# A change to a kernel

A Trainium2 kernel in Tile for eight cores. Each change is traced through the code before it is run; then its result is given, and at the end why.

## The inputs

From the reference program:

~~~python
kernel_name = 'mk_adaln_d1_jaxref_r8_b2a806'
~~~

The reference program's inputs, by name, type and shape, before any split over the cores:

~~~text
L0_attn_hidden_states: bfloat16 [2, 512, 512]
L0_attn_Wq: bfloat16 [512, 4096]
L0_attn_bq: bfloat16 [4096]
L0_attn_Wk: bfloat16 [512, 1024]
L0_attn_bk: bfloat16 [1024]
L0_attn_Wv: bfloat16 [512, 1024]
L0_attn_bv: bfloat16 [1024]
L0_attn_Wo: bfloat16 [4096, 512]
L0_attn_bo: bfloat16 [512]
L0_ffn_gate_w: bfloat16 [8, 512]
L0_ffn_base_w: bfloat16 [512, 512]
L0_ffn_base_b: bfloat16 [512]
L0_ffn_lora_A: bfloat16 [8, 16, 512]
L0_ffn_lora_B: bfloat16 [8, 512, 16]
L0_c: bfloat16 [2, 512]
L0_wmod: bfloat16 [512, 3072]
~~~

## The kernel

This version passes the check below.

~~~python
import contextlib
import numpy as np
import ml_dtypes
import concourse.bass as bass
import concourse.tile as tile
from concourse import mybir
from concourse.libnrt import (
    PhysicalAddress,
    get_dma_mask_from_physical,
    logical_to_physical_core_id,
)
BF = mybir.dt.bfloat16
F32 = mybir.dt.float32
ACTF = mybir.ActivationFunctionType
ALU = mybir.AluOpType
AX = mybir.AxisListType
ENG = mybir.EngineType
EPS = 1e-5
NH = 8
QS = 128.0 ** -0.5
BIG = 3.0e38
def input_shard_spec():
    hd = ("core_b", "hbm")
    return {
        "L0_attn_hidden_states": ("core_a", None, None),
        "L0_c": ("core_a", None),
        "L0_attn_Wq": (None, hd),
        "L0_attn_bq": (hd,),
        "L0_attn_Wk": (None, hd),
        "L0_attn_bk": (hd,),
        "L0_attn_Wv": (None, hd),
        "L0_attn_bv": (hd,),
        "L0_attn_Wo": (hd, None),
    }
def _tables():
    half = 64
    inv = 1.0 / 10000.0 ** (np.arange(half, dtype=np.float32) / half)
    ang = np.arange(512, dtype=np.float32)[None, :] * inv[:, None].astype(np.float32)
    c, s = np.cos(ang), np.sin(ang)
    bf = ml_dtypes.bfloat16
    ident = np.eye(128, dtype=np.float32)
    mask = np.where(np.arange(128)[None, :] <= np.arange(128)[:, None], 0.0, 1e30)
    cs = np.concatenate([np.concatenate([c, c]), np.concatenate([s, -s])], axis=1)
    mk = np.concatenate([np.zeros((128, 384)), mask], axis=1)
    return ident.astype(bf), cs.astype(bf), mk.astype(bf)
def kernel(tc, ins, outs):
    nc = tc.nc
    x, out = ins["L0_attn_hidden_states"], outs[0]
    ident_np, cs_np, mask_np = _tables()
    ident_d = nc.inline_tensor(ident_np, name="ident_d")
    cs_d = nc.inline_tensor(cs_np, name="cs_d")
    mask_d = nc.inline_tensor(mask_np, name="mask_d")
    with contextlib.ExitStack() as st:
        cst = st.enter_context(tc.sbuf_pool(name="cst", bufs=1))
        wk = st.enter_context(tc.sbuf_pool(name="wk", bufs=3))
        pw = st.enter_context(tc.sbuf_pool(name="pw", bufs=4))
        sm = st.enter_context(tc.sbuf_pool(name="sm", bufs=4))
        pss = st.enter_context(tc.psum_pool(name="pss", bufs=4))
        psa = st.enter_context(tc.psum_pool(name="psa", bufs=1))
        tpb = psa.tile([128, 2, 512], BF, name="tpb")
        cpb = psa.tile([128, 2, 256], F32, name="cpb")
        acc = [psa.tile([128, 2, 256], F32, name=f"acc{n}") for n in range(2)]
        tcount = [0]
        def tp_half():
            tcount[0] += 1
            return tpb[:, tcount[0] % 2, :]
        pid = nc.sync.partition_id()
        xt = cst.tile([128, 4, 512], BF, name="xt")
        xi = x[0].rearrange("(i p) d -> p i d", p=128)
        c_rows = cst.tile([4, 128], BF, name="c_rows")
        ident = cst.tile([128, 128], BF, name="ident")
        wm1 = cst.tile([128, 4, 1024], BF, name="wm1")
        cs = cst.tile([128, 1024], BF, name="cs")
        maskt = cst.tile([128, 512], BF, name="maskt")
        wkt = cst.tile([128, 4, 256], BF, name="wkt")
        wqt = cst.tile([128, 4, 1024], BF, name="wqt")
        wvt = cst.tile([128, 4, 256], BF, name="wvt")
        b_rows = cst.tile([20, 128], BF, name="b_rows")
        wmod_v = ins["L0_wmod"].rearrange("(k p) n -> p k n", p=128)
        wq_v = ins["L0_attn_Wq"].rearrange("(k p) n -> p k n", p=128)
        nc.sync.dma_start(out=c_rows[:], in_=ins["L0_c"][0].rearrange("(k p) -> k p", p=128))
        nc.scalar.dma_start(out=ident[:], in_=ident_d[:, :])
        nc.sync.dma_start(out=xt[:, 0, :], in_=xi[:, 0])
        nc.scalar.dma_start(out=xt[:, 1, :], in_=xi[:, 1])
        nc.sync.dma_start(out=xt[:, 2:4, :], in_=xi[:, 2:4])
        nc.scalar.dma_start(out=wm1[:, :, 0:512], in_=wmod_v[:, :, 0:512])
        nc.sync.dma_start(out=wm1[:, :, 512:1024], in_=wmod_v[:, :, 512:1024])
        nc.sync.dma_start(out=wkt[:], in_=ins["L0_attn_Wk"].rearrange("(k p) n -> p k n", p=128))
        nc.sync.dma_start(out=wqt[:, :, 0:256], in_=wq_v[:, :, 0:256])
        nc.sync.dma_start(out=cs[:], in_=cs_d[:, :])
        nc.sync.dma_start(out=wvt[:], in_=ins["L0_attn_Wv"].rearrange("(k p) n -> p k n", p=128))
        for name, lo, n in (("L0_attn_bq", 0, 8), ("L0_attn_bk", 8, 2), ("L0_attn_bv", 10, 2),
                            ("L0_attn_bo", 12, 4), ("L0_ffn_base_b", 16, 4)):
            nc.gpsimd.dma_start(out=b_rows[lo:lo + n, :], in_=ins[name].rearrange("(k p) -> k p", p=128))
        nc.gpsimd.dma_start(out=maskt[:], in_=mask_d[:, :])
        nc.sync.dma_start(out=wqt[:, :, 256:1024], in_=wq_v[:, :, 256:1024])
        wot = cst.tile([128, 8, 512], BF, name="wot")
        nc.sync.dma_start(out=wot[:], in_=ins["L0_attn_Wo"].rearrange("(h p) n -> p h n", p=128))
        wm2 = cst.tile([128, 4, 2048], BF, name="wm2")
        nc.sync.dma_start(out=wm2[:], in_=wmod_v[:, :, 1024:3072])
        bw = cst.tile([128, 4, 512], BF, name="bw")
        nc.sync.dma_start(out=bw[:], in_=ins["L0_ffn_base_w"].rearrange("(o p) d -> p o d", p=128))
        la = cst.tile([128, 512], BF, name="la")
        nc.sync.dma_start(out=la[:], in_=ins["L0_ffn_lora_A"].rearrange("e r d -> (e r) d"))
        gw = cst.tile([8, 512], BF, name="gw")
        nc.sync.dma_start(out=gw[:], in_=ins["L0_ffn_gate_w"][:, :])
        lb = cst.tile([128, 4, 8, 16], BF, name="lb")
        for o in range(4):
            nc.sync.dma_start(out=lb[:, o], in_=ins["L0_ffn_lora_B"].rearrange("e (o p) r -> p o e r", p=128)[:, o])
        xo = cst.tile([128, 512], BF, name="xo")
        for g in range(2):
            nc.sync.dma_start(out=xo[g * 64:(g + 1) * 64, :],
                              in_=x[0, bass.ds((pid % 4) * 64 + (256 if g == 0 else 0), 64), :])
        C, S = cs[:, 0:512], cs[:, 512:1024]
        epst = cst.tile([128, 1], F32, name="epst")
        nc.vector.memset(epst[:], EPS)
        oneb = cst.tile([128, 128], BF, name="oneb")
        nc.vector.memset(oneb[:], 1.0 / 512.0)
        nc.scalar.preload_act_table_set("natural_log_exp_and_others")
        tx = [cst.tile([128, 4, 4, 64], BF, name=f"tx{g}") for g in range(2)]
        rx = [cst.tile([128, 4, 4, 64], BF, name=f"rx{g}") for g in range(2)]
        ysend = [cst.tile([64, 512], BF, name=f"ysend{g}") for g in range(2)]
        yall = [cst.tile([64, 8, 512], BF, name=f"yall{g}") for g in range(2)]
        st.enter_context(tc.manual_schedule())
        mv = cst.tile([128, 4, 2], F32, name="mv")
        rs = cst.tile([128, 4], F32, name="rs")
        silT = cst.tile([128, 4], BF, name="silT")
        xn = cst.tile([128, 4, 512], BF, name="xn")
        hT = cst.tile([128, 4, 512], BF, name="hT")
        def stats(i):
            stt = sm.tile([128, 6], F32, name="stt")
            nc.vector.bn_stats(stt[:], xt[:, i, :])
            nc.vector.bn_aggr(mv[:, i, :], stt[:])
        def rstd(i):
            nc.scalar.activation(rs[:, i:i + 2], mv[:, i:i + 2, 1], ACTF.Ln, bias=epst[:])
            nc.scalar.activation(rs[:, i:i + 2], rs[:, i:i + 2], ACTF.Exp, scale=-0.5)
        def norm(i):
            nc.vector.tensor_scalar(xn[:, i, :], xt[:, i, :], mv[:, i, 0:1], rs[:, i:i + 1],
                                    ALU.subtract, ALU.mult)
        def warm(n):
            for _ in range(n):
                nc.tensor.matmul(cpb[:, 0, 0:128], lhsT=oneb[:], rhs=oneb[:], start=True, stop=True)
        hps = [pss.tile([128, 2, 512], BF, name="ps") for _ in range(2)]
        def xtrans(i):
            for k in range(4):
                nc.tensor.transpose(hps[k // 2][:, k % 2, i * 128:(i + 1) * 128],
                                    xn[:, i, k * 128:(k + 1) * 128], ident[:])
        warm(26)
        cT = tp_half()
        nc.tensor.transpose(cT[:, 0:4], c_rows[:], ident[0:4, 0:4])
        warm(16)
        e_c = sm.tile([128, 4], F32, name="e_c")
        nmr = cst.tile([128, 1], F32, name="nmr")
        nc.scalar.activation(e_c[:], cT[:, 0:4], ACTF.Exp, scale=-1.0)
        stats(0)
        stats(1)
        rstd(0)
        nc.vector.tensor_scalar_add(e_c[:], e_c[:], 1.0)
        nc.vector.reciprocal(e_c[:], e_c[:])
        nc.vector.tensor_tensor(silT[:], cT[:, 0:4], e_c[:], ALU.mult)
        stats(2)
        norm(0)
        xtrans(0)
        stats(3)
        rstd(2)
        norm(1)
        warm(4)
        xtrans(1)
        nc.vector.scalar_tensor_tensor(nmr[:], mv[:, 2, 0:1], -1.0, rs[:, 2:3], ALU.mult, ALU.mult)
        nc.scalar.activation(xn[:, 2, :], xt[:, 2, :], ACTF.Identity, bias=nmr[:], scale=rs[:, 2:3])
        norm(3)
        warm(4)
        mod_ps = pss.tile([128, 8], F32, name="ps")
        for j in range(8):
            for k in range(4):
                nc.tensor.matmul(mod_ps[:, j:j + 1], lhsT=wm1[:, k, j * 128:(j + 1) * 128],
                                 rhs=silT[:, k:k + 1], start=(k == 0), stop=(k == 3))
        xtrans(3)
        xtrans(2)
        warm(8)
        sa = cst.tile([128, 4], F32, name="sa")
        ca1 = cst.tile([128, 4], F32, name="ca1")
        nc.vector.tensor_copy(sa[:], mod_ps[:, 0:4])
        nc.vector.tensor_scalar_add(ca1[:], mod_ps[:, 4:8], 1.0)
        for k in range(4):
            tp = hps[k // 2][:, k % 2, :]
            if k % 2 == 0:
                nc.vector.tensor_scalar(hT[:, k, :], tp, ca1[:, k:k + 1], sa[:, k:k + 1], ALU.mult, ALU.add)
            else:
                nc.scalar.activation(hT[:, k, :], tp, ACTF.Identity, bias=sa[:, k:k + 1], scale=ca1[:, k:k + 1])
        bp = tp_half()
        nc.tensor.transpose(bp[:, 0:20], b_rows[:], ident[0:20, 0:20])
        bT = cst.tile([128, 20], F32, name="bT")
        nc.vector.tensor_copy(bT[:], bp[:, 0:20])
        bqs = cst.tile([128, 8], F32, name="bqs")
        nc.vector.tensor_scalar_mul(bqs[:], bT[:, 0:8], -QS)
        kr = cst.tile([128, 2, 512], BF, name="kr")
        qr = cst.tile([128, NH, 512], BF, name="qr")
        vt = cst.tile([128, 4, 256], BF, name="vt")
        def rope(dst, ps, bias, scale, fast=False):
            qb = wk.tile([128, 512], BF, name="qb")
            nc.scalar.activation(qb[:], ps, ACTF.Identity, bias=bias, scale=scale)
            t1 = wk.tile([128, 512], BF, name="t1")
            t2 = wk.tile([128, 512], BF, name="t2")
            e = nc.vector if fast else nc.gpsimd
            if not fast:
                e.tensor_tensor(t1[:], qb[:], C, ALU.mult)
            def rest():
                if fast:
                    e.tensor_tensor(t1[:], qb[:], C, ALU.mult)
                nc.vector.tensor_tensor(t2[0:64, :], qb[64:128, :], S[64:128, :], ALU.mult)
                nc.vector.tensor_tensor(t2[64:128, :], qb[0:64, :], S[0:64, :], ALU.mult)
                e.tensor_tensor(dst, t1[:], t2[:], ALU.add)
            return rest
        def proj(wt, col):
            ps = pss.tile([128, 512], F32, name="ps")
            for k in range(4):
                nc.tensor.matmul(ps[:], lhsT=wt[:, k, col:col + 128], rhs=hT[:, k, :],
                                 start=(k == 0), stop=(k == 3))
            return ps
        def proj_k(g, fast=False):
            ps = proj(wkt, g * 128)
            return rope(kr[:, g, :], ps[:], bT[:, 8 + g:9 + g], 1.0, fast)
        def proj_q(h, fast=False):
            ps = proj(wqt, h * 128)
            return rope(qr[:, h, :], ps[:], bqs[:, h:h + 1], -QS, fast)
        def proj_v(i2):
            ps = pss.tile([128, 512], F32, name="ps")
            for i in (2 * i2, 2 * i2 + 1):
                for k in range(4):
                    nc.tensor.matmul(ps[:, (i % 2) * 256:(i % 2 + 1) * 256],
                                     lhsT=hT[:, k, i * 128:(i + 1) * 128], rhs=wvt[:, k, :],
                                     start=(k == 0), stop=(k == 3))
            nc.scalar.copy(vt[:, 2 * i2:2 * i2 + 2, :].rearrange("p i n -> p (i n)"), ps[:])
        mdx = cst.tile([128, 16], F32, name="mdx")
        gb2 = cst.tile([128, 4], F32, name="gb2")
        gabo = cst.tile([128, 4], F32, name="gabo")
        gbb = cst.tile([128, 4], F32, name="gbb")
        bwT = cst.tile([128, 4, 512], BF, name="bwT")
        laT = cst.tile([128, 4, 128], BF, name="laT")
        gwT = cst.tile([128, 4, 8], BF, name="gwT")
        lbT = cst.tile([128, 512], BF, name="lbT")
        xr = cst.tile([128, 4, 128], F32, name="xr")
        xc = cst.tile([128, 4, 128], F32, name="xc")
        def mod2():
            mp = pss.tile([128, 16], F32, name="ps")
            for j in range(16):
                for k in range(4):
                    nc.tensor.matmul(mp[:, j:j + 1], lhsT=wm2[:, k, j * 128:(j + 1) * 128],
                                     rhs=silT[:, k:k + 1], start=(k == 0), stop=(k == 3))
            sg = sm.tile([128, 16], F32, name="sg")
            nc.vector.tensor_scalar(sg[:], mp[:], 0.0, 0.5, ALU.is_ge, ALU.subtract)
            nc.scalar.activation(mdx[:], mp[:], ACTF.Abs, scale=2.0)
            nc.vector.scalar_tensor_tensor(mdx[:], mdx[:], 0.5, sg[:], ALU.max, ALU.mult)
            nc.vector.tensor_copy(mdx[:, 4:8], mp[:, 4:8])
            nc.vector.tensor_scalar_add(mdx[:, 8:12], mp[:, 8:12], 1.0)
            nc.vector.tensor_scalar_mul(gb2[:], mdx[:, 12:16], 2.0)
            nc.vector.tensor_tensor(gabo[:], mdx[:, 0:4], bT[:, 12:16], ALU.mult)
            nc.vector.tensor_tensor(gbb[:], mdx[:, 12:16], bT[:, 16:20], ALU.mult)
        def gb_fold(o):
            nc.vector.tensor_scalar_mul(bw[:, o, :], bw[:, o, :], mdx[:, 12 + o:13 + o])
            lbo = lb[:, o].rearrange("p e r -> p (e r)")
            nc.vector.tensor_scalar_mul(lbo, lbo, gb2[:, o:o + 1])
        def const_bw(k):
            tp = tp_half()
            for o in range(4):
                nc.tensor.transpose(tp[:, o * 128:(o + 1) * 128], bw[:, o, k * 128:(k + 1) * 128], ident[:])
            nc.scalar.copy(bwT[:, k, :], tp)
        def const_lora():
            tp = tp_half()
            for k in range(4):
                nc.tensor.transpose(tp[:, k * 128:(k + 1) * 128], la[:, k * 128:(k + 1) * 128], ident[:])
            nc.vector.tensor_copy(laT[:].rearrange("p k e -> p (k e)"), tp)
            tp = tp_half()
            for k in range(4):
                nc.tensor.transpose(tp[:, k * 8:(k + 1) * 8], gw[:, k * 128:(k + 1) * 128], ident[0:8, 0:8])
            nc.vector.tensor_copy(gwT[:].rearrange("p k e -> p (k e)"), tp[:, 0:32])
        def const_lb():
            tp = tp_half()
            for o in range(4):
                nc.tensor.transpose(tp[:, o * 128:(o + 1) * 128], lb[:, o].rearrange("p e r -> p (e r)"), ident[:])
            nc.scalar.copy(lbT[:], tp)
        def const_x():
            tp = tp_half()
            for k in range(4):
                nc.tensor.transpose(tp[:, k * 128:(k + 1) * 128], xo[:, k * 128:(k + 1) * 128], ident[:])
            for k in range(4):
                nc.vector.tensor_scalar_add(xr[:, k, :], tp[:, k * 128:(k + 1) * 128], gabo[:, k:k + 1])
                nc.vector.tensor_scalar_add(xc[:, k, :], xr[:, k, :], gbb[:, k:k + 1])
        class Unit:
            def __init__(self, h, tiles, grp):
                self.h, self.tiles, self.grp = h, tiles, grp
            def scores(self):
                h, g = self.h, self.h // 4
                n = len(self.tiles)
                self.off = [0] * n
                for a in range(1, n):
                    self.off[a] = self.off[a - 1] + (self.tiles[a - 1] + 1) * 128
                self.tot = self.off[-1] + (self.tiles[-1] + 1) * 128
                self.nm = sm.tile([128, 2], F32, name="nm")
                self.ls = sm.tile([128, 2], F32, name="ls")
                self.pr = pw.tile([128, 512], BF, name="pr")
                self.sp = pss.tile([128, 512], F32, name="ps")
                for a, i in enumerate(self.tiles):
                    L = (i + 1) * 128
                    nc.tensor.matmul(self.sp[:, self.off[a]:self.off[a] + L],
                                     lhsT=qr[:, h, i * 128:(i + 1) * 128], rhs=kr[:, g, 0:L],
                                     start=True, stop=True)
            def softmax(self):
                for a, i in enumerate(self.tiles):
                    L = (i + 1) * 128
                    s = self.sp[:, self.off[a]:self.off[a] + L]
                    nc.vector.tensor_tensor_reduce(s, s, maskt[:, 512 - L:512], 1.0, BIG, ALU.add, ALU.min,
                                                   self.nm[:, a:a + 1])
                for a, i in enumerate(self.tiles):
                    L = (i + 1) * 128
                    o = self.off[a]
                    nc.scalar.activation(self.pr[:, o:o + L], self.sp[:, o:o + L], ACTF.Exp, scale=-1.0,
                                         bias=self.nm[:, a:a + 1], accum_out=self.ls[:, a:a + 1])
            def scale(self):
                n = len(self.tiles)
                nc.vector.reciprocal(self.ls[:, 0:n], self.ls[:, 0:n])
                for a, i in enumerate(self.tiles):
                    p = self.pr[:, self.off[a]:self.off[a] + (i + 1) * 128]
                    if i == 3:
                        nc.scalar.mul(p, p, self.ls[:, a:a + 1])
                    else:
                        nc.vector.tensor_scalar_mul(p, p, self.ls[:, a:a + 1])
            def transp(self):
                tp = tp_half()
                self.pt = pw.tile([128, 512], BF, name="pt")
                for j in range(self.tot // 128):
                    nc.tensor.transpose(tp[:, j * 128:(j + 1) * 128], self.pr[:, j * 128:(j + 1) * 128], ident[:])
                nc.vector.tensor_copy(self.pt[:, 0:self.tot], tp[:, 0:self.tot])
            def pv(self):
                h, g = self.h, self.h // 4
                cp = cpb[:, h % 2, :]
                for a, i in enumerate(self.tiles):
                    q0 = (i % 2) * 128
                    for j in range(i + 1):
                        p0 = self.off[a] + j * 128
                        nc.tensor.matmul(cp[:, q0:q0 + 128], lhsT=vt[:, j, g * 128:(g + 1) * 128],
                                         rhs=self.pt[:, p0:p0 + 128], start=(j == 0), stop=(j == i))
        ctx = {}
        def ctx_evac(h, grp):
            g = h // 4
            c = wk.tile([128, 256], BF, name="ctx")
            nc.scalar.activation(c[:], cpb[:, h % 2, :], ACTF.Identity, bias=bT[:, 10 + g:11 + g])
            ctx[h] = c
        def wo(h):
            for n in range(4):
                nc.tensor.matmul(acc[n // 2][:, n % 2, :], lhsT=wot[:, h, n * 128:(n + 1) * 128], rhs=ctx[h][:],
                                 start=(h == 0 and n % 2 == 0), stop=(h == NH - 1 and n % 2 == 1))
        def acc_evac(g):
            for n in range(4):
                src = acc[n // 2][:, n % 2, :].rearrange("p (j t) -> p j t", j=4)
                if n % 2 == 0:
                    nc.scalar.activation(tx[g][:, :, n, :], src, ACTF.Copy, scale=mdx[:, n:n + 1])
                else:
                    nc.vector.tensor_scalar_mul(tx[g][:, :, n, :], src, mdx[:, n:n + 1])
        with tc.collective(replica_groups=[list(range(8))], sems=4,
                           shared_outs=[r[:] for r in rx] + [y[:] for y in yall]) as cc:
            def arms():
                for arm in tc.SwitchCoreId([ENG.Pool]):
                    chip = arm.logical - arm.logical % 8
                    yield arm, arm.logical % 8, [
                        logical_to_physical_core_id(chip + r, arm.node_id_4) for r in range(8)]
            def dst_of(arm, phys, ap, sem):
                pa = PhysicalAddress.from_phys(phys, node_id=arm.node_id_4)
                return bass.Dst(ap, rid=pa.rid, pnc=pa.pnc, write_sem=sem.sem)
            def exchange(g):
                for arm, me, phys in arms():
                    b, s = me // 4, me % 4
                    cc.remote_dma_fused([
                        bass.RemoteDMATransfer(
                            dma_engine_mask=0xF << (4 * (s ^ j)), src=tx[g][:, j],
                            dst=dst_of(arm, phys[4 * b + j], rx[g][:, s], cc.sems[g]))
                        for j in range(4)])
                cc.wait_inc(cc.sems[g], 16, acquire=[rx[g][:]])
            def send_y(g):
                for arm, me, phys in arms():
                    if me:
                        cc.remote_dma_fused([bass.RemoteDMATransfer(
                            dma_engine_mask=get_dma_mask_from_physical(phys[me], phys[0]), src=ysend[g][:],
                            dst=dst_of(arm, phys[0], yall[g][:, me], cc.sems[2 + g]))])
            def wait_y(g):
                for arm, me, phys in arms():
                    if not me:
                        cc.wait_inc(cc.sems[2 + g], sum(
                            get_dma_mask_from_physical(phys[r], phys[0]).bit_count() for r in range(1, 8)),
                            acquire=[yall[g][:]])
            def chain(g):
                tok = slice(g * 64, (g + 1) * 64)
                xp = pss.tile([128, 4, 64], F32, name="ps")
                for s in range(4):
                    nc.tensor.matmul(xp[:].rearrange("p k t -> p (k t)"), lhsT=ident[:],
                                     rhs=rx[g][:, s].rearrange("p k t -> p (k t)"), start=(s == 0), stop=(s == 3))
                x1 = sm.tile([128, 4, 64], BF, name="x1")
                nc.vector.tensor_tensor(x1[:], xp[:], xr[:, :, tok], ALU.add)
                sq = sm.tile([128, 4, 64], BF, name="sq")
                nc.vector.tensor_tensor(sq[:], x1[:], x1[:], ALU.mult)
                x1c = sm.tile([128, 4, 64], BF, name="x1c")
                yield
                stp = pss.tile([128, 2, 64], F32, name="ps")
                for k in range(4):
                    nc.tensor.matmul(stp[:, 0, :], lhsT=oneb[:], rhs=x1[:, k, :], start=(k == 0), stop=(k == 3))
                for k in range(4):
                    nc.tensor.matmul(stp[:, 1, :], lhsT=oneb[:], rhs=sq[:, k, :], start=(k == 0), stop=(k == 3))
                var = sm.tile([128, 64], F32, name="var")
                nc.scalar.activation(var[:], stp[:, 0, :], ACTF.Square)
                nc.vector.tensor_tensor(x1c[:], xp[:], xc[:, :, tok], ALU.add)
                nc.vector.tensor_tensor(var[:], stp[:, 1, :], var[:], ALU.subtract)
                nc.scalar.activation(var[:], var[:], ACTF.Ln, bias=epst[:])
                nc.scalar.activation(var[:], var[:], ACTF.Exp, scale=-0.5)
                u = sm.tile([128, 4, 64], F32, name="u")
                nc.vector.tensor_tensor(u[:], x1[:], stp[:, 0:1, :].broadcast_to([128, 4, 64]), ALU.subtract)
                nc.vector.tensor_tensor(u[:], u[:], var[:].rearrange("p (o t) -> p o t", o=1)
                                        .broadcast_to([128, 4, 64]), ALU.mult)
                h2 = sm.tile([128, 4, 64], BF, name="h2")
                for k in range(4):
                    if k % 2 == 0:
                        nc.vector.tensor_scalar(h2[:, k, :], u[:, k, :], mdx[:, 8 + k:9 + k], mdx[:, 4 + k:5 + k],
                                                ALU.mult, ALU.add)
                    else:
                        nc.scalar.activation(h2[:, k, :], u[:, k, :], ACTF.Identity, bias=mdx[:, 4 + k:5 + k],
                                             scale=mdx[:, 8 + k:9 + k])
                yield
                gp = pss.tile([128, 128], F32, name="ps")
                lgp, lowp = gp[0:64, 0:8], gp[:, 64:128]
                for k in range(4):
                    nc.tensor.matmul(lgp, lhsT=h2[:, k, :], rhs=gwT[:, k, :], start=(k == 0), stop=(k == 3))
                for k in range(4):
                    nc.tensor.matmul(lowp, lhsT=laT[:, k, :], rhs=h2[:, k, :], start=(k == 0), stop=(k == 3))
                yp = pss.tile([64, 512], F32, name="ps")
                for k in range(4):
                    nc.tensor.matmul(yp[:], lhsT=h2[:, k, :], rhs=bwT[:, k, :], start=(k == 0), stop=False)
                for k in range(4):
                    nc.tensor.matmul(yp[:, k * 128:(k + 1) * 128], lhsT=x1c[:, k, :], rhs=ident[:],
                                     start=False, stop=False)
                m8 = sm.tile([64, 8], F32, name="m8")
                nc.vector.max(m8[:], lgp)
                nm1 = sm.tile([64, 1], F32, name="nm1")
                nc.vector.tensor_scalar_mul(nm1[:], m8[:, 0:1], -1.0)
                ex = sm.tile([64, 8], F32, name="ex")
                nc.scalar.activation(ex[:], lgp, ACTF.Exp, bias=nm1[:])
                low = sm.tile([128, 64], F32, name="low")
                nc.scalar.copy(low[:], lowp)
                wg = sm.tile([64, 8], F32, name="wg")
                ws = sm.tile([64, 1], F32, name="ws")
                nc.vector.scalar_tensor_tensor(wg[:], lgp, m8[:, 1:2], ex[:], ALU.is_ge, ALU.mult, accum_out=ws[:])
                nc.vector.reciprocal(ws[:], ws[:])
                wx = sm.tile([64, 8, 16], BF, name="wx")
                nc.vector.tensor_scalar_mul(wx[:], wg[:].rearrange("p (e o) -> p e o", o=1)
                                            .broadcast_to([64, 8, 16]), ws[:])
                yield
                tp = tp_half()
                nc.tensor.transpose(tp[:, 0:64], wx[:].rearrange("p e r -> p (e r)"), ident[0:64, 0:64])
                lw = sm.tile([128, 64], BF, name="lw")
                nc.vector.tensor_tensor(lw[:], tp[:, 0:64], low[:], ALU.mult)
                yield
                nc.tensor.matmul(yp[:], lhsT=lw[:], rhs=lbT[:], start=False, stop=True)
                nc.scalar.copy(ysend[g][:, 0:256], yp[:, 0:256])
                nc.vector.tensor_copy(ysend[g][:, 256:512], yp[:, 256:512])
                send_y(g)
            adds = []
            def flush(n=9):
                while adds and n:
                    adds.pop(0)()
                    n -= 1
            adds.append(proj_k(0, True))
            adds.append(proj_q(0, True))
            flush()
            proj_v(0)
            adds.append(proj_q(1))
            proj_v(1)
            ua = [Unit(h, [i], 0) for h in range(NH) for i in (3, 2)]
            ub = [Unit(h, [1, 0], 1) for h in range(NH)]
            units = ua + ub
            NU = len(units)
            units[0].scores()
            chA = None
            for t in range(NU + 4):
                if t + 1 < NU:
                    units[t + 1].scores()
                if t < NU:
                    units[t].softmax()
                done = None
                if 3 <= t < NU + 3:
                    units[t - 3].pv()
                    if units[t - 3].tiles[0] != 3:
                        done = units[t - 3]
                if 1 <= t <= NU:
                    units[t - 1].scale()
                if 2 <= t < NU + 2:
                    units[t - 2].transp()
                if done:
                    ctx_evac(done.h, done.grp)
                if 4 <= t:
                    u = units[t - 4]
                    if u.tiles[0] != 3:
                        wo(u.h)
                        if u.h == NH - 1 and u.grp == 0:
                            acc_evac(0)
                            exchange(0)
                flush()
                h = t // 2 + 2
                if h < NH and t % 2 == 0:
                    adds.append(proj_q(h))
                if t == 3:
                    adds.append(proj_k(1))
                if t == 9:
                    mod2()
                if 10 <= t < 14:
                    gb_fold(t - 10)
                if t == 14:
                    const_x()
                if t == 15:
                    const_lora()
                if 16 <= t < 20:
                    const_bw(t - 16)
                if t == 20:
                    const_lb()
                if t == 21:
                    chA = chain(0)
                if t >= 21:
                    next(chA, None)
            acc_evac(1)
            exchange(1)
            for _ in chA:
                pass
            wait_y(0)
            for _ in chain(1):
                pass
            wait_y(1)
        ov = out.rearrange("b (g s p) d -> g p b s d", g=2, p=64)
        for arm in tc.SwitchCoreId([ENG.SP, ENG.Activation]):
            if arm.logical % 8 == 0:
                for g in range(2):
                    o = ov[1 - g]
                    nc.sync.dma_start(out=o[:, 0, 0], in_=ysend[g][:])
                    nc.scalar.dma_start(out=o[:, 0, 1:4], in_=yall[g][:, 1:4])
                    nc.sync.dma_start(out=o[:, 1], in_=yall[g][:, 4:8])
~~~

## The check

Each version is built for the chip and then run in the instruction-level simulator with its race detector on. The run must end, and the outputs must be finite and agree with the reference within bounds. A version can fail by a data race, a semaphore race, a deadlock, NaN or inf, wrong values, a read of memory that it has not written, or a refusal by the build. The simulator fills memory that was never written with NaN and refuses most reads of bytes that still belong to an earlier tile. Tile gives a tile its slot at its first write; tiles of one tag take their slots in the order in which the code first writes them, while other ready work may be reordered; a deadlock over slots is found when the kernel is built.

## Change 1, to the kernel above

~~~diff
--- before.py
+++ after.py
@@ -55,15 +55,13 @@
         wk = st.enter_context(tc.sbuf_pool(name="wk", bufs=3))
         pw = st.enter_context(tc.sbuf_pool(name="pw", bufs=4))
         sm = st.enter_context(tc.sbuf_pool(name="sm", bufs=4))
-        pss = st.enter_context(tc.psum_pool(name="pss", bufs=4))
+        pss = st.enter_context(tc.psum_pool(name="pss", bufs=3))
+        pst = st.enter_context(tc.psum_pool(name="pst", bufs=2))
         psa = st.enter_context(tc.psum_pool(name="psa", bufs=1))
-        tpb = psa.tile([128, 2, 512], BF, name="tpb")
-        cpb = psa.tile([128, 2, 256], F32, name="cpb")
+        cpb = psa.tile([128, 256], F32, name="cpb")
         acc = [psa.tile([128, 2, 256], F32, name=f"acc{n}") for n in range(2)]
-        tcount = [0]
         def tp_half():
-            tcount[0] += 1
-            return tpb[:, tcount[0] % 2, :]
+            return pst.tile([128, 512], BF, name="tp")
         pid = nc.sync.partition_id()
         xt = cst.tile([128, 4, 512], BF, name="xt")
         xi = x[0].rearrange("(i p) d -> p i d", p=128)
@@ -139,7 +137,7 @@
                                     ALU.subtract, ALU.mult)
         def warm(n):
             for _ in range(n):
-                nc.tensor.matmul(cpb[:, 0, 0:128], lhsT=oneb[:], rhs=oneb[:], start=True, stop=True)
+                nc.tensor.matmul(cpb[:, 0:128], lhsT=oneb[:], rhs=oneb[:], start=True, stop=True)
         hps = [pss.tile([128, 2, 512], BF, name="ps") for _ in range(2)]
         def xtrans(i):
             for k in range(4):
@@ -184,7 +182,7 @@
         nc.vector.tensor_scalar_add(ca1[:], mod_ps[:, 4:8], 1.0)
         for k in range(4):
             tp = hps[k // 2][:, k % 2, :]
-            if k % 2 == 0:
+            if k < 2:
                 nc.vector.tensor_scalar(hT[:, k, :], tp, ca1[:, k:k + 1], sa[:, k:k + 1], ALU.mult, ALU.add)
             else:
                 nc.scalar.activation(hT[:, k, :], tp, ACTF.Identity, bias=sa[:, k:k + 1], scale=ca1[:, k:k + 1])
@@ -214,7 +212,7 @@
             return rest
         def proj(wt, col):
             ps = pss.tile([128, 512], F32, name="ps")
-            for k in range(4):
+            for k in (0, 2, 1, 3):
                 nc.tensor.matmul(ps[:], lhsT=wt[:, k, col:col + 128], rhs=hT[:, k, :],
                                  start=(k == 0), stop=(k == 3))
             return ps
@@ -265,12 +263,12 @@
             tp = tp_half()
             for o in range(4):
                 nc.tensor.transpose(tp[:, o * 128:(o + 1) * 128], bw[:, o, k * 128:(k + 1) * 128], ident[:])
-            nc.scalar.copy(bwT[:, k, :], tp)
+            nc.scalar.copy(bwT[:, k, :], tp[:])
         def const_lora():
             tp = tp_half()
             for k in range(4):
                 nc.tensor.transpose(tp[:, k * 128:(k + 1) * 128], la[:, k * 128:(k + 1) * 128], ident[:])
-            nc.vector.tensor_copy(laT[:].rearrange("p k e -> p (k e)"), tp)
+            nc.vector.tensor_copy(laT[:].rearrange("p k e -> p (k e)"), tp[:])
             tp = tp_half()
             for k in range(4):
                 nc.tensor.transpose(tp[:, k * 8:(k + 1) * 8], gw[:, k * 128:(k + 1) * 128], ident[0:8, 0:8])
@@ -279,7 +277,7 @@
             tp = tp_half()
             for o in range(4):
                 nc.tensor.transpose(tp[:, o * 128:(o + 1) * 128], lb[:, o].rearrange("p e r -> p (e r)"), ident[:])
-            nc.scalar.copy(lbT[:], tp)
+            nc.scalar.copy(lbT[:], tp[:])
         def const_x():
             tp = tp_half()
             for k in range(4):
@@ -320,21 +318,24 @@
             def scale(self):
                 n = len(self.tiles)
                 nc.vector.reciprocal(self.ls[:, 0:n], self.ls[:, 0:n])
+                self.dg = pw.tile([128, 2, 128], BF, name="dg")
                 for a, i in enumerate(self.tiles):
-                    p = self.pr[:, self.off[a]:self.off[a] + (i + 1) * 128]
-                    if i == 3:
-                        nc.scalar.mul(p, p, self.ls[:, a:a + 1])
-                    else:
-                        nc.vector.tensor_scalar_mul(p, p, self.ls[:, a:a + 1])
+                    nc.vector.tensor_scalar_mul(self.dg[:, a, :], ident[:], self.ls[:, a:a + 1])
             def transp(self):
                 tp = tp_half()
                 self.pt = pw.tile([128, 512], BF, name="pt")
-                for j in range(self.tot // 128):
-                    nc.tensor.transpose(tp[:, j * 128:(j + 1) * 128], self.pr[:, j * 128:(j + 1) * 128], ident[:])
-                nc.vector.tensor_copy(self.pt[:, 0:self.tot], tp[:, 0:self.tot])
+                for a, i in enumerate(self.tiles):
+                    for j in range(i + 1):
+                        p0 = self.off[a] + j * 128
+                        nc.tensor.matmul(tp[:, p0:p0 + 128], lhsT=self.pr[:, p0:p0 + 128], rhs=self.dg[:, a, :],
+                                         start=True, stop=True)
+                if self.tiles[0] == 2:
+                    nc.scalar.copy(self.pt[:, 0:self.tot], tp[:, 0:self.tot])
+                else:
+                    nc.vector.tensor_copy(self.pt[:, 0:self.tot], tp[:, 0:self.tot])
             def pv(self):
                 h, g = self.h, self.h // 4
-                cp = cpb[:, h % 2, :]
+                cp = cpb[:]
                 for a, i in enumerate(self.tiles):
                     q0 = (i % 2) * 128
                     for j in range(i + 1):
@@ -345,7 +346,7 @@
         def ctx_evac(h, grp):
             g = h // 4
             c = wk.tile([128, 256], BF, name="ctx")
-            nc.scalar.activation(c[:], cpb[:, h % 2, :], ACTF.Identity, bias=bT[:, 10 + g:11 + g])
+            nc.scalar.activation(c[:], cpb[:], ACTF.Identity, bias=bT[:, 10 + g:11 + g])
             ctx[h] = c
         def wo(h):
             for n in range(4):
@@ -354,7 +355,7 @@
         def acc_evac(g):
             for n in range(4):
                 src = acc[n // 2][:, n % 2, :].rearrange("p (j t) -> p j t", j=4)
-                if n % 2 == 0:
+                if n < 2:
                     nc.scalar.activation(tx[g][:, :, n, :], src, ACTF.Copy, scale=mdx[:, n:n + 1])
                 else:
                     nc.vector.tensor_scalar_mul(tx[g][:, :, n, :], src, mdx[:, n:n + 1])
@@ -431,12 +432,16 @@
                     nc.tensor.matmul(lgp, lhsT=h2[:, k, :], rhs=gwT[:, k, :], start=(k == 0), stop=(k == 3))
                 for k in range(4):
                     nc.tensor.matmul(lowp, lhsT=laT[:, k, :], rhs=h2[:, k, :], start=(k == 0), stop=(k == 3))
-                yp = pss.tile([64, 512], F32, name="ps")
-                for k in range(4):
-                    nc.tensor.matmul(yp[:], lhsT=h2[:, k, :], rhs=bwT[:, k, :], start=(k == 0), stop=False)
-                for k in range(4):
-                    nc.tensor.matmul(yp[:, k * 128:(k + 1) * 128], lhsT=x1c[:, k, :], rhs=ident[:],
-                                     start=False, stop=False)
+                def base():
+                    yp = pss.tile([64, 512], F32, name="ps")
+                    for k in range(4):
+                        nc.tensor.matmul(yp[:], lhsT=h2[:, k, :], rhs=bwT[:, k, :], start=(k == 0), stop=False)
+                    for k in range(4):
+                        nc.tensor.matmul(yp[:, k * 128:(k + 1) * 128], lhsT=x1c[:, k, :], rhs=ident[:],
+                                         start=False, stop=False)
+                    return yp
+                if g:
+                    yp = base()
                 m8 = sm.tile([64, 8], F32, name="m8")
                 nc.vector.max(m8[:], lgp)
                 nm1 = sm.tile([64, 1], F32, name="nm1")
@@ -458,9 +463,10 @@
                 lw = sm.tile([128, 64], BF, name="lw")
                 nc.vector.tensor_tensor(lw[:], tp[:, 0:64], low[:], ALU.mult)
                 yield
+                if not g:
+                    yp = base()
                 nc.tensor.matmul(yp[:], lhsT=lw[:], rhs=lbT[:], start=False, stop=True)
-                nc.scalar.copy(ysend[g][:, 0:256], yp[:, 0:256])
-                nc.vector.tensor_copy(ysend[g][:, 256:512], yp[:, 256:512])
+                nc.scalar.copy(ysend[g][:], yp[:])
                 send_y(g)
             adds = []
             def flush(n=9):
~~~

### Trace

1. The diff, hunk by hunk.
 - Pools: `pss` drops from 4 to 3 slots. A new `pst` has 2 slots, `tpb` goes, `cpb` becomes `[128, 256]` F32, and `tp_half` returns a fresh bf16 tile of tag `tp`.
 - `warm`: writes `cpb[:, 0:128]`.
 - hT evacuation: k 0 and 1 go to VectorE, 2 and 3 to ScalarE (`hps[0]`, `hps[1]`).
 - `proj`: k order 0, 2, 1, 3.
 - `const_bw`, `const_lora`, `const_lb`: `tp` becomes `tp[:]`.
 - `scale`: a new tile `dg` (pw, `[128, 2, 128]` bf16) holds `ident` times `ls`; `pr` is no longer scaled in place.
 - `transp`: `nc.tensor.matmul` of `pr` against `dg` into `tp`; the copy is split between ScalarE and VectorE.
 - `pv`, `ctx_evac`: one `cpb` for every head.
 - `acc_evac`: engine chosen by n < 2.
 - `chain`: `base()` allocates `yp`, late for g = 0; `ysend` comes from one ScalarE copy.

2. PSUM space. `pss` takes 3 banks and `pst` 2 (512 bf16 is 1 KiB, padded to a bank). `cpb` takes 1 (1 KiB, padded) and `acc` 2. That is 8 of 8, so it fits. In SBUF, `dg` adds 4 × 512 B = 2 KiB per partition, which is small growth.

3. Do three `pss` slots suffice in the prologue? `hps[0]` and `hps[1]` are written by `xtrans(0)`, and `mod_ps` is the third. The next is `proj_k(0)`'s `ps`, which needs a release. `hps[0]` is released by the hT operations for k = 0, 1, `hps[1]` by those for k = 2, 3, and `mod_ps` by the `sa` and `ca1` operations. All of these stand before the first `proj`, and none needs a later PE instruction.

4. The loop, with NU = 16 + 8 = 24.
 - Trip 0: `units[0].scores()` and `units[1].scores()` hold two slots. `softmax(0)` frees one, and `proj_q(2)` takes and releases one within `rope`'s activation.
 - Trip 9: units 9 and 10 hold slots, then `mp` in `mod2`, read in the same call.
 - Trip 21: unit 22's `sp` is live after `softmax(21)`, then `xp`.
 - Trip 22: unit 23's `sp` makes three. `softmax(22)` frees one, and `stp` takes it. `x1c` reads `xp` and releases it.
 - Trip 23: `softmax(23)` frees the last score tile, and `gp` comes.
 - Trip 25: `yp` comes from `base()`.
 No first write waits on a reader that stands behind it, so no slot cycle appears.

5. `chain(1)`: `xp`, `stp`, `gp`, then `yp` as fourth. `xp`'s last reader, the `x1c` add, stands before `gp`'s first write, so a slot returns. For g = 0, `base()` reads `h2` and `x1c` two yields later. Both are `sm` tags with 4 slots and one tile per chain, so they still hold their data. `yp` is bound before `lhsT=lw[:]` in both branches.

6. Tag `tp`, two slots. `cT` is read by the `e_c` exponential and the `silT` product, `bp` by `bT`. Each `transp` tile is copied at once. `const_lora` takes two in a row, each read directly after its transposes. Could a third be needed while two are unread? No printed place defers a `tp` read beyond the next `tp_half()` call.

7. `dg` life: trip t writes `dg` of unit t-1 and reads `dg` of unit t-2, so two are live of four. `pr` is written at trip t and last read at `transp` in trip t+2, so three of four. `ls[:, 0:n]` is written by `accum_out` for exactly n tiles. Only `dg[:, a, :]` with a < n is read, and exactly that was written.

8. Arithmetic of `transp`. By the Trainium skill's tensor engine page, a matmul gives lhsT.T @ rhs. With `pr` as lhsT, out[key, q] = pr[q, key] · ls[q], the normalised transpose, so the values agree in exact arithmetic. The bf16 rounding of `ls` costs about 2^-9.

9. Is the output of this new matmul legal? Before: `nc.tensor.transpose(tp[...], self.pr[...], ident[:])`, a transpose of bf16 into a bf16 tile. Now: `nc.tensor.matmul(tp[:, p0:p0 + 128], lhsT=self.pr[...], rhs=self.dg[:, a, :], start=True, stop=True)`. The tile is `pst.tile([128, 512], BF, name="tp")`, so an ordinary matmul names a bf16 PSUM destination. The Trainium skill's PSUM page gives TensorE's write as fp32 on trn2, with transposes the sole exception, writing their input dtype uncast. A bf16 matmul output belongs to another chip. Here `dg` is not an identity and no transpose mode is asked for, so the exception does not apply.

10. Can anything in the diff lift this? Every other ordinary matmul writes an F32 tile: `cpb`, `acc`, `ps`, `sp`, `mod_ps`, `mp`, `xp`, `stp`, `gp`, `yp`. No wrapper or flag permitting low precision surrounds `transp`. The instruction is created for unit 0 at trip 2, while the kernel is being built, on every core. Whether the builder checks the destination dtype is not among the printed lines.

11. `cpb` with one buffer. Unit h tile 3 writes columns 128:256, tile 2 writes 0:128, and `ctx_evac(h)` follows in that trip. Head h+1's `pv` stands in the next trip, after the evacuation, so Tile orders the write behind the read. Each group is closed before the next `start` clears the bank's bits, so no partial sum is lost.

12. `proj`: the first k issued is 0 (start) and the last 3 (stop), so the accumulation is whole. `acc_evac`: n = 0, 1 read `acc[0]` on ScalarE and n = 2, 3 read `acc[1]` on VectorE; all four `tx` columns are written. `ysend` is written in full before `send_y`. No semaphore or wait that the kernel itself writes is altered.

13. Weighing. Slots, lifetimes, accumulation flags and arithmetic close. What remains is step 9's bf16 destination of an ordinary matmul, met at build time on every schedule, before any run. The forecast is a refusal by the build. The doubt is that the builder might let the dtype through, in which case the values would be near enough for a pass.

Verdict before the run: the build refuses it (chance of passing: 35 in 100).

### Result

The version was refused by the build.

~~~text
AssertionError: matmul output must be fp32 out.dtype=bfloat16
~~~

## Trying a fix

Step 9 found it: `out.dtype=bfloat16` is the dtype of `tp` in `transp`, where `nc.tensor.matmul` replaced the transpose. That tile has to be F32; the tiles from `tp_half` that true transposes write must stay bf16, so only `transp` changes its allocation.

~~~diff
--- before.py
+++ after.py
@@ -323,5 +323,5 @@
                     nc.vector.tensor_scalar_mul(self.dg[:, a, :], ident[:], self.ls[:, a:a + 1])
             def transp(self):
-                tp = tp_half()
+                tp = pst.tile([128, 512], F32, name="tp")
                 self.pt = pw.tile([128, 512], BF, name="pt")
                 for a, i in enumerate(self.tiles):
~~~

Every ordinary matmul now writes F32. The tile holds 512 words, 2 KiB, exactly one bank, so `pst` keeps 2 banks and PSUM stays at 8 of 8. It keeps tag `tp`, whose two slots already serve every caller. The copies into `pt` cast to bf16. The remaining risk is a second fault hidden behind the refusal, in the slot order of three `pss` tiles or in the rounded reciprocals; steps 4 to 8 make that small. Chance of passing: 88 in 100.

The patched version passed the check.

The run confirms that with an F32 `tp` in `transp` the build accepts every matmul and the slots, values and race detector also hold; the patched version was not run on a chip. The patch cures the fault. It gives up no part of the change and no bank, since the bf16 tile was padded to a bank already, and adds no wait of its own. No run tested any hunk of the change alone.

## Why change 1 failed

The rule is that on trn2 an ordinary matmul writes fp32 to PSUM, and only a transpose writes its input dtype uncast. It comes from the Trainium skill's PSUM page, and the build enforces it. In the passing kernel, every TensorE write to the bf16 tiles `tpb` and `hps` was an `nc.tensor.transpose`, which the exception covers.

On a chip. The build refuses this version, so no program exists and nothing reaches a chip.

The trace in hindsight. Step 9 decided it: it set the bf16 tile against the fp32 rule and saw that the exception for transposes does not apply. Step 10 cleared the other matmuls and rightly noted that the builder's check is not printed; the message settles that open doubt. The patched version keeps the change's slots, the shared `cpb` and the late `base()`, and it passed the check, which agrees with steps 2 to 8, 11 and 12.

To carry over. When a `nc.tensor.transpose` is turned into a `nc.tensor.matmul`, for example to fold in a scale, check the dtype of the PSUM tile it writes: a bf16 tile that suited the transpose is refused for the matmul on trn2.
